# Attention score banks: the first query tile's scores move beside the second tile's, and the waits on score maxima change

A Trainium2 kernel in raw Bass, reviewed for correctness before it was run.

## The reference

~~~python
import numpy as np
import jax
import jax.numpy as jnp
def _softmax(x, axis=-1):
    return jax.nn.softmax(x, axis=axis)
def _gelu(x):
    return jax.nn.gelu(x, approximate=True)
def _silu(x):
    return jax.nn.silu(x)
def _sigmoid(x):
    return jax.nn.sigmoid(x)
def _layernorm(x, axis=-1, eps=1e-05):
    m = jnp.mean(x, axis=axis, keepdims=True)
    v = jnp.var(x, axis=axis, keepdims=True)
    return (x - m) / jnp.sqrt(v + eps)
def _scatter_add(tgt, idx, src, axis=0):
    return tgt.at[idx].add(src)
def _segment_sum(src, seg, n):
    return jax.ops.segment_sum(src, seg, n)
kernel_name = 'mk_macaron_d1_jaxref_r8_08ded8'
def setup_inputs(seed: int=0):
    np.random.seed(seed)
    _w = jnp.asarray
    def _L0_attn_setup():
        import jax, jax.numpy as jnp
        import numpy as np
        B, SQ, HIDDEN = (2, 256, 256)
        HEADS, GROUPS, KVC = (16, 4, 128)
        HPG = HEADS // GROUPS
        LAYER_INDEX = 1
        SCALE = KVC ** (-0.5)
        key = jax.random.key(seed)
        k1, k2, k3, k4 = jax.random.split(key, 4)
        return {'x': jax.random.normal(k1, (B, SQ, HIDDEN), jnp.float32), 'w_q': jax.random.normal(k2, (HIDDEN, HEADS * KVC), jnp.float32) * 0.02, 'w_kv': jax.random.normal(k3, (HIDDEN, 2 * GROUPS * KVC), jnp.float32) * 0.02, 'w_dense': jax.random.normal(k4, (HEADS * KVC, HIDDEN), jnp.float32) * 0.02}
    _L0_attn_in = _L0_attn_setup()
    def _L0_ffn_setup():
        import jax, jax.numpy as jnp
        import numpy as np
        MIN_EXPERTS = 2
        NEG_INF = -1000000000.0
        def _l2norm(x, axis):
            return x / jnp.maximum(jnp.linalg.norm(x, axis=axis, keepdims=True), 1e-12)
        def _ste(x):
            return x + jax.lax.stop_gradient((x > 0).astype(x.dtype) - x)
        def _forward(hidden_states, sim_matrix, gates, q_proj, k_proj, v_proj, o_proj):
            B, T, C = hidden_states.shape
            E = gates.shape[0]
            H = q_proj.shape[-1]
            x = hidden_states.reshape(B * T, C)
            logits = _l2norm(x, -1) @ _l2norm(sim_matrix, 0) - jax.nn.sigmoid(gates)
            gated = jax.nn.relu(logits)
            mask = _ste(gated)
            inactive = jnp.sum(mask, axis=1) == 0
            fb_idx = jax.lax.top_k(logits, MIN_EXPERTS)[1]
            fb_mask = jnp.max(jax.nn.one_hot(fb_idx, E, dtype=mask.dtype), axis=1)
            mask = jnp.where(inactive[:, None] & (fb_mask > 0), jnp.ones_like(mask), mask)
            masked_logits = jnp.where(mask > 0, gated, jnp.full_like(gated, NEG_INF))
            probs = jax.nn.softmax(masked_logits, axis=-1)
            w = probs * (mask > 0)
            def mix(proj):
                pe = jnp.einsum('nc,ech->neh', x, proj)
                return jnp.einsum('ne,neh->nh', w, pe).reshape(B, T, H)
            q, k, v = (mix(q_proj), mix(k_proj), mix(v_proj))
            scale = 1.0 / jnp.sqrt(jnp.asarray(H, dtype=q.dtype))
            scores = jnp.einsum('bqh,bkh->bqk', q, k) * scale
            causal = jnp.tril(jnp.ones((T, T), dtype=bool))
            scores = jnp.where(causal[None], scores, jnp.full_like(scores, NEG_INF))
            attn = jax.nn.softmax(scores, axis=-1)
            ao = jnp.einsum('bqk,bkh->bqh', attn, v).reshape(B * T, H)
            wa = jnp.einsum('ne,nh->enh', w, ao)
            out = jnp.einsum('enh,ehc->nc', wa, o_proj)
            return out.reshape(B, T, C)
        key = jax.random.key(seed)
        ks = jax.random.split(key, 6)
        B, T, C, H, E = (4, 256, 256, 128, 16)
        xavier_qkv = float(np.sqrt(2.0 / (C + H)))
        return {'hidden_states': jax.random.normal(ks[0], (B, T, C), dtype=jnp.float32), 'sim_matrix': jax.random.normal(ks[1], (C, E), dtype=jnp.float32), 'gates': jnp.full((E,), -6.0, dtype=jnp.float32), 'q_proj': jax.random.normal(ks[2], (E, C, H), dtype=jnp.float32) * xavier_qkv, 'k_proj': jax.random.normal(ks[3], (E, C, H), dtype=jnp.float32) * xavier_qkv, 'v_proj': jax.random.normal(ks[4], (E, C, H), dtype=jnp.float32) * xavier_qkv, 'o_proj': jax.random.normal(ks[5], (E, H, C), dtype=jnp.float32) * xavier_qkv}
    _L0_ffn_in = _L0_ffn_setup()
    _d = {'L0_attn_x': _L0_attn_in['x'], 'L0_attn_w_q': _L0_attn_in['w_q'], 'L0_attn_w_kv': _L0_attn_in['w_kv'], 'L0_attn_w_dense': _L0_attn_in['w_dense'], 'L0_ffn_sim_matrix': _L0_ffn_in['sim_matrix'], 'L0_ffn_gates': _L0_ffn_in['gates'], 'L0_ffn_q_proj': _L0_ffn_in['q_proj'], 'L0_ffn_k_proj': _L0_ffn_in['k_proj'], 'L0_ffn_v_proj': _L0_ffn_in['v_proj'], 'L0_ffn_o_proj': _L0_ffn_in['o_proj']}
    _x0 = _d['L0_attn_x']
    _d['L0_attn_x'] = jax.random.normal(jax.random.fold_in(jax.random.key(seed), 1), (8, 512, 256), dtype=_x0.dtype)
    del _x0
    return _d
def reference(L0_attn_x, L0_attn_w_q, L0_attn_w_kv, L0_attn_w_dense, L0_ffn_sim_matrix, L0_ffn_gates, L0_ffn_q_proj, L0_ffn_k_proj, L0_ffn_v_proj, L0_ffn_o_proj):
    def _L0_attn_ref(x, w_q, w_kv, w_dense):
        import jax, jax.numpy as jnp
        import numpy as np
        B, SQ, HIDDEN = (2, 256, 256)
        HEADS, GROUPS, KVC = (16, 4, 128)
        HPG = HEADS // GROUPS
        LAYER_INDEX = 1
        SCALE = KVC ** (-0.5)
        b, sq, _ = x.shape
        sk = sq
        q = jnp.einsum('bsh,he->bse', x, w_q).reshape(b, sq, GROUPS, HPG, KVC)
        kv = jnp.einsum('bsh,he->bse', x, w_kv)
        k, v = jnp.split(kv, 2, axis=-1)
        k = k.reshape(b, sk, GROUPS, KVC)
        v = v.reshape(b, sk, GROUPS, KVC)
        scores = jnp.einsum('bqgpd,bkgd->bgqpk', q, k) * (SCALE / LAYER_INDEX)
        scores = scores.astype(jnp.float32) * LAYER_INDEX
        causal = jnp.arange(sq)[:, None] >= jnp.arange(sk)[None, :]
        scores = jnp.where(causal[None, None, :, None, :], scores, -jnp.inf)
        probs = jax.nn.softmax(scores, axis=-1).astype(x.dtype)
        ctx = jnp.einsum('bgqpk,bkgd->bqgpd', probs, v).reshape(b, sq, HEADS * KVC)
        return jnp.einsum('bse,eh->bsh', ctx, w_dense)
    def _L0_ffn_ref(hidden_states, sim_matrix, gates, q_proj, k_proj, v_proj, o_proj):
        import jax, jax.numpy as jnp
        import numpy as np
        MIN_EXPERTS = 2
        NEG_INF = -1000000000.0
        def _l2norm(x, axis):
            return x / jnp.maximum(jnp.linalg.norm(x, axis=axis, keepdims=True), 1e-12)
        def _ste(x):
            return x + jax.lax.stop_gradient((x > 0).astype(x.dtype) - x)
        def _forward(hidden_states, sim_matrix, gates, q_proj, k_proj, v_proj, o_proj):
            B, T, C = hidden_states.shape
            E = gates.shape[0]
            H = q_proj.shape[-1]
            x = hidden_states.reshape(B * T, C)
            logits = _l2norm(x, -1) @ _l2norm(sim_matrix, 0) - jax.nn.sigmoid(gates)
            gated = jax.nn.relu(logits)
            mask = _ste(gated)
            inactive = jnp.sum(mask, axis=1) == 0
            fb_idx = jax.lax.top_k(logits, MIN_EXPERTS)[1]
            fb_mask = jnp.max(jax.nn.one_hot(fb_idx, E, dtype=mask.dtype), axis=1)
            mask = jnp.where(inactive[:, None] & (fb_mask > 0), jnp.ones_like(mask), mask)
            masked_logits = jnp.where(mask > 0, gated, jnp.full_like(gated, NEG_INF))
            probs = jax.nn.softmax(masked_logits, axis=-1)
            w = probs * (mask > 0)
            def mix(proj):
                pe = jnp.einsum('nc,ech->neh', x, proj)
                return jnp.einsum('ne,neh->nh', w, pe).reshape(B, T, H)
            q, k, v = (mix(q_proj), mix(k_proj), mix(v_proj))
            scale = 1.0 / jnp.sqrt(jnp.asarray(H, dtype=q.dtype))
            scores = jnp.einsum('bqh,bkh->bqk', q, k) * scale
            causal = jnp.tril(jnp.ones((T, T), dtype=bool))
            scores = jnp.where(causal[None], scores, jnp.full_like(scores, NEG_INF))
            attn = jax.nn.softmax(scores, axis=-1)
            ao = jnp.einsum('bqk,bkh->bqh', attn, v).reshape(B * T, H)
            wa = jnp.einsum('ne,nh->enh', w, ao)
            out = jnp.einsum('enh,ehc->nc', wa, o_proj)
            return out.reshape(B, T, C)
        return _forward(hidden_states, sim_matrix, gates, q_proj, k_proj, v_proj, o_proj)
    x = L0_attn_x
    x = x + 0.5 * _L0_ffn_ref(_layernorm(x, axis=-1), L0_ffn_sim_matrix, L0_ffn_gates, L0_ffn_q_proj, L0_ffn_k_proj, L0_ffn_v_proj, L0_ffn_o_proj)
    x = x + _L0_attn_ref(_layernorm(x, axis=-1), L0_attn_w_q, L0_attn_w_kv, L0_attn_w_dense)
    x = x + 0.5 * _L0_ffn_ref(_layernorm(x, axis=-1), L0_ffn_sim_matrix, L0_ffn_gates, L0_ffn_q_proj, L0_ffn_k_proj, L0_ffn_v_proj, L0_ffn_o_proj)
    return x
_drawn_inputs = setup_inputs
def setup_inputs(seed=0):
    import zlib
    import numpy as np
    out = dict(_drawn_inputs(seed))
    spreads = {'L0_ffn_gates': (-6.0, 0.6)}
    factors = {'L0_attn_w_q': 8.0,
     'L0_ffn_sim_matrix': 3.716,
     'L0_ffn_q_proj': 8.0,
     'L0_ffn_k_proj': 8.0,
     'L0_ffn_v_proj': 3.191,
     'L0_ffn_o_proj': 3.233}
    for name, (base, spread) in spreads.items():
        noise = np.random.default_rng([zlib.crc32(name.encode()), seed]).standard_normal(out[name].shape)
        drawn = base * np.exp(spread * noise) if base else spread * noise
        out[name] = jnp.asarray(drawn.astype(out[name].dtype))
    for name, factor in factors.items():
        out[name] = (out[name] * factor).astype(out[name].dtype)
    return out
~~~

## The kernel before

This version passed the check below.

Parts that the change does not touch are left out, as marked.

~~~python
import math
from contextlib import ExitStack
import concourse.bass as bass
from concourse import mybir
ALU = mybir.AluOpType
ACT = mybir.ActivationFunctionType
AX = mybir.AxisListType
F32 = mybir.dt.float32
F32R = mybir.dt.float32r
BF16 = mybir.dt.bfloat16
F16 = mybir.dt.float16
P = 128
B, SEQ, C = 8, 512, 256
CK = C // P
QT = SEQ // P
TILES = B * QT
E, H = 16, 128
HEADS, GROUPS, D = 16, 4, 128
PER = HEADS // GROUPS
LN_EPS = 1e-5
NORM_MIN = 1e-12
SCALE = float(H) ** -0.5
MASKED = -1e30
BIGGEST = 3e38
QKV = 3 * H
OG = E // 2
WIDE = QKV + 2 * E
RING = 4
STAGE_MIX, MIX_IN_FLIGHT = 10, 4
STAGE_OUT, OUT_IN_FLIGHT = 4, 2
AHEAD = 3
LATE_OUT = 7
EARLY_LO = (14, 15)
ON_POOL = (5, 7, 13)
# ... lines 35 to 47 left out
HL = 2
K_COLS = GROUPS * D
Q_COLS = 1024
EARLY = 8
LATE = 4
class AttentionWeights:
    def __init__(self, nc, ctx, w_q, w_kv, w_dense):
# ... lines 55 to 62 left out
        self.loaded = [ctx.enter_context(nc.semaphore(f"aw_loaded{i}")) for i in range(EARLY)]
        self.hi = ctx.enter_context(nc.semaphore("aw_hi"))
        self.lo = ctx.enter_context(nc.semaphore("aw_lo"))
        self.lo_pool = ctx.enter_context(nc.semaphore("aw_lo_pool"))
# ... lines 67 to 71 left out
    def place(self, nc, at, small):
# ... lines 73 to 79 left out
        for name, shape in self.shapes().items():
            size = 4 * math.prod(shape[1:])
            if name != "kT":
                self.early[name] = nc.alloc_sbuf_tensor_at(f"early_{name}", shape, F32R, offset=at)
            at += size
            self.end[name] = at
    def parts(self, n, dst=None, stage=None):
        _, name, k, col, width = self.pieces[n]
        dst = self.early[name] if dst is None else dst
        stage = self.raw[n] if n < EARLY else stage[:, (n - EARLY) % (LATE - 1)]
        return stage[:, 0:width], dst[:, 0, k, col:col + width], dst[:, 1, k, col:col + width]
    def wait_loaded(self, eng, n):
        eng.wait_ge(self.loaded[n % EARLY], 16 * (n // EARLY + 1))
    def split_hi(self, act, n, dst=None, stage=None):
        raw, hi, _ = self.parts(n, dst, stage)
        self.wait_loaded(act, n)
        act.activation(hi, raw, ACT.Copy).then_inc(self.hi, 1)
    def split_lo(self, dve, n):
        raw, hi, lo = self.parts(n)
        dve.wait_ge(self.hi, n + 1)
        dve.tensor_tensor(lo, raw, as_f32(hi), ALU.subtract).then_inc(self.lo, 1)
    def split_lo_pool(self, pool, n, dst=None, stage=None):
        raw, hi, lo = self.parts(n, dst, stage)
        pool.wait_ge(self.hi, n + 1)
        pool.tensor_tensor(lo, raw, as_f32(hi), ALU.subtract).then_inc(self.lo_pool, 1)
class Constants:
    def __init__(self, nc, ctx, m):
        def sb(n, shape):
            return ctx.enter_context(nc.sbuf_tensor(n, shape, F32))
        def sem(n):
            return ctx.enter_context(nc.semaphore(n))
# ... lines 111 to 139 left out
    def inverse_norm(self, pool):
        pool.wait_ge(self.copied, 1)
        pool.tensor_scalar(self.norm[:], self.norm[:], NORM_MIN ** 2, None, ALU.max).then_inc(self.clamped, 1)
        pool.wait_ge(self.clamped, 1)
        pool.tensor_tensor(self.rnorm[:], self.norm[:], self.m.power[:, 0:E], ALU.pow).then_inc(self.powered, 1)
# ... lines 145 to 153 left out
    def sigmoids(self, dve):
        dve.wait_ge(self.gexp, 1)
        dve.tensor_scalar(self.gate[:], self.gate[:], 1.0, None, ALU.add).then_inc(self.gsum, 1)
        dve.wait_ge(self.gsum, 1)
        dve.reciprocal(self.m.sig[:], self.gate[:]).then_inc(self.gsum, 1)
# ... lines 159 to 193 left out
def ffn(nc, m, name, aw, sim_matrix, gates, q_proj, k_proj, v_proj, o_proj, x_in, out):
    with ExitStack() as ctx:
        def sb(n, shape, dt=F32):
            return ctx.enter_context(nc.sbuf_tensor(f"{name}_{n}", shape, dt))
        def ps(n):
            return ctx.enter_context(nc.psum_tensor(f"{name}_{n}", [P, 512], F32))
        def sem(n):
            return ctx.enter_context(nc.semaphore(f"{name}_{n}"))
# ... lines 202 to 246 left out
        qkv = sb("qkv", [P, QKV])
        qT = sb("qT", [P, 2, P], F32R)
        kT = sb("kT", [P, QT, 2, P], F32R)
        v = sb("v", [P, QT, 2, H], F32R)
        s_bias = sb("score_bias", [P, 1])
# ... lines 252 to 261 left out
        tr = ps("transposes")
        sc = ps("scores")
        pt = ps("probs_av")
        const = Constants(nc, ctx, m) if aw else None
# ... lines 266 to 288 left out
        NORMED = TILES + QT if aw else TILES
# ... lines 290 to 322 left out
        def _(sp):
# ... lines 324 to 362 left out
            if aw:
                for n in range(EARLY):
# ... lines 365 to 369 left out
                    if n == EARLY - 2:
                        last_tile_past(sp, aw.second_end)
                    src, _, _, _, width = aw.pieces[n]
                    raw = aw.parts(n)[0]
                    sp.dma_start(raw, src).then_inc(aw.loaded[n % EARLY], 16)
            if out is not None:
                out_rows = out.rearrange("b (t p) c -> b p t c", p=P)
# ... lines 377 to 382 left out
        def _(pe):
# ... lines 384 to 406 left out
            def mix_first(T, t):
# ... lines 408 to 414 left out
                for k in range(CK):
                    for h, wh in ((0, 0), (0, 1), (1, 0)):
                        moving = mix_half(0, 1)[:, k] if wh else gate_columns(slice(0, WIDE))[:, k]
                        width = QKV if wh else WIDE
                        last = pe.matmul(head[:, 0:width], yT[:, t % 2, h, k * P:(k + 1) * P], moving,
                                         start=(n == 0), stop=(n == 3 * CK - 1))
                        n += 1
# ... lines 422 to 440 left out
            def scores(T, t):
                n = (t + 1) * P
                pe.wait_ge(qk_hi, T + 1)
                pe.wait_ge(qk_lo, T + 1)
                out_ap = sc[:, 0:n].rearrange("p (j k) -> p j k", k=P)
                for i, (h, kh) in enumerate(((0, 0), (1, 0), (0, 1))):
                    last = pe.matmul(out_ap, qT[:, h], kT[:, 0:t + 1, kh], start=(i == 0), stop=(i == 2))
                last.then_inc(scores_ready, 1)
            def transpose_probs(T, t):
# ... lines 450 to 490 left out
            if const:
                const.sums(pe, sc[:, 0:E], odd[:, 0, 0:P])
                pe.wait_ge(const.filled, 8)
            transpose_y(0, 0)
# ... lines 495 to 497 left out
        def _(dve):
# ... lines 499 to 522 left out
            def gate_dot(T, t):
                dve.wait_ge(head_ready, T + 1)
                dve.tensor_copy(dot[:], head[:, QKV + E:WIDE]).then_inc(logit_done, 1)
                dve.wait_ge(logit_done, 3 * T + 1)
                dve.tensor_tensor(dot[:], head[:, QKV:QKV + E], dot[:], ALU.add).then_inc(dot_read, 1)
            def gate_logit(T, t):
                dve.wait_ge(dot_read, T + 1)
# ... lines 530 to 533 left out
            def gate_top(T, t):
                dve.wait_ge(logit_done, 3 * T + 2)
                settle(dve)
                dve.max(top[:], logit[:]).then_inc(top_done, 1)
            def gate_key_top(T, t):
                dve.wait_ge(pool_gate, 9 * T + 6)
                settle(dve)
                dve.max(key_top[:], key[:]).then_inc(key_top_done, 1)
            def gate_kept(T, t):
                dve.wait_ge(pool_gate, 9 * T + 9)
                dve.wait_ge(g_exp_done, T + 1)
                dve.tensor_tensor(g_kept[:], g_exp[:], chosen[:], ALU.mult).then_inc(kept_done, 1)
            def gate_sum(T, t):
                dve.wait_ge(kept_done, T + 1)
                dve.tensor_reduce(g_sum[:], g_kept[:], AX.X, ALU.add).then_inc(logit_done, 1)
            def gate_rsum(T, t):
                dve.wait_ge(logit_done, 3 * T + 3)
# ... lines 551 to 554 left out
            def sum_mix(T, t, e):
# ... lines 556 to 569 left out
                else:
                    dve.scalar_tensor_tensor(into, bank[:, 0:QKV], w[:, t, e:e + 1], into,
                                             ALU.mult, ALU.add).then_inc(mix_done, 1)
            def sum_output(T, t, g, bank):
                dve.wait_ge(out_ready, OG * T + g + 1)
# ... lines 575 to 580 left out
                wt = w_out[:, t % 2]
                dve.scalar_tensor_tensor(x, bank[:, 0:C], wt[:, 2 * g:2 * g + 1], x, ALU.mult, ALU.add)
                if g == 0:
                    dve.tensor_scalar(odd[:, t % 2], bank[:, C:2 * C], wt[:, 1:2], None, ALU.mult).then_inc(out_done, 1)
                else:
                    dve.scalar_tensor_tensor(odd[:, t % 2], bank[:, C:2 * C], wt[:, 2 * g + 1:2 * g + 2], odd[:, t % 2],
                                             ALU.mult, ALU.add).then_inc(out_done, 1)
            def split_qk(T, t):
                dve.wait_ge(qk_hi, T + 1)
                dve.tensor_tensor(qT[:, 1], tr[:, 0:P], as_f32(qT[:, 0]), ALU.subtract)
                dve.tensor_tensor(kT[:, t, 1], tr[:, P:2 * P], as_f32(kT[:, t, 0]), ALU.subtract).then_inc(qk_lo, 1)
            def score_max(T, t):
                n = (t + 1) * P
                dve.wait_ge(scores_ready, T + 1)
                reach(dve, pt_tr, T)
                settle(dve)
                dve.tensor_tensor_reduce(prob[:, 0:n], sc[:, 0:n], m.causal[:, SEQ - n:], -SCALE, BIGGEST,
                                         ALU.add, ALU.min, s_bias[:]).then_inc(sbias_done, 1)
            def split_probs(T, t):
                n = (t + 1) * P
# ... lines 601 to 609 left out
            def sum_av(T, t):
# ... lines 611 to 613 left out
                dve.wait_ge(av_half_done, T + 1)
                dve.tensor_tensor(av[:], pt[:, 0:P], av_half[:], ALU.add).then_inc(av_done, 1)
            def split_weights(n):
                if n in ON_POOL:
                    return
                raw, hi, lo = weight_halves(n)
                hi_done(dve, n)
                dve.tensor_tensor(lo, raw, as_f32(hi), ALU.subtract).then_inc(w_lo, 1)
            def slot(T, t):
                nxt, prev, nn = (t + 1) % QT, (t + 3) % QT, (t + 2) % QT
# ... lines 624 to 676 left out
            if const:
                const.copy_sums(dve, sc[:, 0:E])
                const.sigmoids(dve)
            ln_apply(0, 0)
# ... lines 681 to 701 left out
        def _(act):
# ... lines 703 to 710 left out
            def split_qk(T, t):
                act.wait_ge(qk_tr, T + 1)
                act.activation(qT[:, 0], tr[:, 0:P], ACT.Copy)
                act.activation(kT[:, t, 0], tr[:, P:2 * P], ACT.Copy).then_inc(qk_hi, 1)
            def gate_exp(T, t):
                act.wait_ge(pool_gate, 9 * T + 3)
# ... lines 717 to 728 left out
            def split_weights(n):
                raw, hi, lo = weight_halves(n)
                staged(act, n)
                if n == E:
                    split_done(act, E - 1)
                    split_done(act, ON_POOL[-1])
                act.activation(hi, raw, ACT.Copy).then_inc(w_hi, 1)
            def slot(T, t):
                for e in range(E):
# ... lines 738 to 770 left out
        def _(pool):
            def ln_rstd(T, t):
                pool.wait_ge(mv_done, T + 1)
                reach(pool, rstd_done, T)
                settle(pool)
                pool.tensor_scalar(var_eps[:], mv[:, t % 2, 1:2], LN_EPS, None, ALU.add).then_inc(var_done, 1)
                pool.wait_ge(var_done, T + 1)
                reach(pool, y_done, T - 1)
                pool.tensor_tensor(rstd[:, t % 2:t % 2 + 1], var_eps[:], m.power[:, 0:1], ALU.pow).then_inc(rstd_done, 1)
            def y_rnorm(T, t):
                pool.wait_ge(ss_done, T + 1)
                reach(pool, rn_done, T)
                settle(pool)
                pool.tensor_scalar(y_ss_min[:], y_ss[:, t % 2:t % 2 + 1], NORM_MIN ** 2, None, ALU.max).then_inc(ss_min_done, 1)
                pool.wait_ge(ss_min_done, T + 1)
                reach(pool, logit_done, 3 * (T - 2) + 2)
                pool.tensor_tensor(y_rn[:, t % 2:t % 2 + 1], y_ss_min[:], m.power[:, 0:1], ALU.pow).then_inc(rn_done, 1)
            def gate_choice(T, t):
# ... lines 789 to 793 left out
                pool.tensor_scalar(idle[:], top[:, 0:1], 0.0, None, ALU.is_le).then_inc(pool_gate, 1)
                pool.tensor_scalar(neg_max[:], top[:, 0:1], 0.0, -1.0, ALU.max, ALU.mult).then_inc(pool_gate, 1)
                pool.tensor_scalar(gated[:], logit[:], 0.0, None, ALU.max).then_inc(pool_gate, 1)
                pool.tensor_scalar(at_second[:], logit[:], top[:, 1:2], None, ALU.is_ge)
                pool.tensor_scalar(at_first[:], logit[:], top[:, 0:1], None, ALU.is_ge).then_inc(pool_gate, 1)
                pool.wait_ge(pool_gate, n + 4)
                pool.tensor_tensor(at_rank[:], at_second[:], m.rank[:], ALU.mult).then_inc(pool_gate, 1)
                pool.wait_ge(pool_gate, n + 5)
                pool.tensor_tensor(key[:], at_rank[:], at_first[:], ALU.add).then_inc(pool_gate, 1)
                pool.tensor_scalar(active[:], logit[:], 0.0, None, ALU.is_gt).then_inc(pool_gate, 1)
            def gate_chosen(T, t):
# ... lines 805 to 809 left out
                pool.wait_ge(pool_gate, n + 8)
                pool.tensor_tensor(chosen[:], fallback[:], active[:], ALU.add).then_inc(pool_gate, 1)
            def merge_qkv(T, t):
                a = acc[:, t % 2]
                pool.wait_ge(mix_done, E * T + E)
                reach(pool, qk_tr, T)
                pool.tensor_tensor(qkv[:, 0:2 * H], a[:, 0, 0:2 * H], a[:, 1, 0:2 * H], ALU.add).then_inc(merged, 1)
                reach(pool, v_lo, T)
                pool.tensor_tensor(qkv[:, 2 * H:], a[:, 0, 2 * H:], a[:, 1, 2 * H:], ALU.add).then_inc(merged, 1)
            def split_v(T, t):
                pool.wait_ge(merged, 2 * T + 2)
# ... lines 821 to 830 left out
            def merge_x(T, t):
                pool.wait_ge(out_done, OG * T + OG)
                x = tile_of(m.x, T)
                pool.tensor_tensor(x, x, odd[:, t % 2], ALU.add).then_inc(x_merged, 1)
            def split_weights(n):
                raw, hi, lo = weight_halves(n)
                hi_done(pool, n)
                pool.tensor_tensor(lo, raw, as_f32(hi), ALU.subtract).then_inc(w_lo_pool, 1)
            def slot(T, t):
                nxt, prev, nn = (t + 1) % QT, (t + 3) % QT, (t + 2) % QT
# ... lines 841 to 878 left out
PAIR_STEP = 4 * P
LONG_COLS = 14 * P
SHORT_COLS = 6 * P
LAST_LAG = 4
PROB_SCALE = 2.0 ** 15
PROB_AT = (0, P, 3 * P, 6 * P)
PROB_COLS = 10 * P
# ... lines 886 to 894 left out
PROLOGUE = [("z", 0), ("z", 1), ("q", 0), ("k", 0)]
NEXT_ITEM = [("z", 0), ("z", 1), ("q", 0), ("k", 0)]
USES = [(h, place, what) for h in range(HEADS) for place, what in sorted(projections(h).items())]
ITEM_USES = len(USES)
# ... lines 899 to 906 left out
def attention_slots(slot):
# ... lines 908 to 913 left out
    return run
def turn_of(i):
    return QT - 1 - i
def unit(b, h, lag):
# ... lines 918 to 922 left out
def attention(nc, m, aw):
    with ExitStack() as ctx:
        def sb(n, shape, dt=F32):
            return ctx.enter_context(nc.sbuf_tensor(f"attn_{n}", shape, dt))
        def ps(n):
            return ctx.enter_context(nc.psum_tensor(f"attn_{n}", [P, 512], F32))
        def sem(n):
            return ctx.enter_context(nc.semaphore(f"attn_{n}"))
        kT_at = nc.sbuf_base
        kT = nc.alloc_sbuf_tensor_at("attn_kT", [P, GROUPS, HL, SEQ], F32R, offset=kT_at)
        sb("early_space", [P, aw.words()])
        wk, wv, wq = aw.early["wk"], aw.early["wv"], aw.early["wq"]
# ... lines 935 to 941 left out
        v = sb("v", [P, QT, HL, K_COLS], F32R)
        qT = sb("qT", [P, 2, HL, SEQ], F32R)
        s_bias = sb("score_neg_max", [P, 2, QT])
        p_sum = sb("prob_sum", [P, 2, QT])
        p_rsum = sb("prob_rsum", [P, 2, QT])
        expo = sb("exponentials", [P, PROB_COLS])
        p_factor = sb("prob_factor", [P, 2, QT])
        prob = sb("probs", [P, HL * PROB_COLS], F16)
# ... lines 950 to 955 left out
        pj = [ps(f"projections{i}") for i in range(2)]
        sc = [ps(f"scores{i}") for i in range(QT - 1)]
        cx = ps("ctx")
        dn = [ps("dense0"), ps("dense1")]
        stats_done, mv_done, var_done, rstd_done, z_done = sem("stats"), sem("mv"), sem("var_eps"), sem("rstd"), sem("z")
        pj_ready, pj_hi, pj_lo = sem("pj_ready"), sem("pj_hi"), sem("pj_lo")
        s_summed = sem("s_summed")
        s_ready, s_max, e_done, r_done = sem("s_ready"), sem("s_max"), sem("exp"), sem("rsum")
        p_hi, p_lo = sem("prob_hi"), sem("prob_lo")
        t_landed = [sem(f"turned{i}") for i in range(QT // 2)]
        long_cast, short_cast = sem("long_probsT"), sem("short_probsT")
        c_ready, c_hi, c_lo = sem("c_ready"), sem("c_hi"), sem("c_lo")
        d_ready, x_added = sem("d_ready"), sem("x_added")
        block = ctx.enter_context(nc.Block())
        def use_halves(n, what):
            bank = pj[n % 2]
            if what[0] == "z":
                at = slice(what[1] * 2 * P, (what[1] + 1) * 2 * P)
                return bank[:].rearrange("p (k n) -> p k n", k=CK), zT[:, 0, :, at], zT[:, 1, :, at]
            if what[0] == "q":
                return bank[:], qT[:, what[1] % 2, 0], qT[:, what[1] % 2, 1]
            if what[0] == "k":
                return bank[:], kT[:, what[1], 0], kT[:, what[1], 1]
            pair, j = what[1:]
            at = slice(pair * 2 * D, (pair + 1) * 2 * D)
            return bank[:, 0:2 * D], v[:, j, 0, at], v[:, j, 1, at]
        def prob_halves(i):
            at = HL * PROB_AT[i]
            return prob[:, at:at + HL * (i + 1) * P]
        def prob_half(half, i):
            return prob_halves(i).rearrange("p (j h k) -> p j h k", h=HL, k=P)[:, :, half]
        def pair_of(i):
            return i // 2
        def pair_columns(pair):
            at, to = HL * PROB_AT[2 * pair], HL * (PROB_AT[2 * pair + 1] + (2 * pair + 2) * P)
            return prob[:, at:to]
        def turned(n, pair):
            return turned_long[:, n % 2] if pair else turned_short[:, n % 3]
        def landed(n, i):
            at = HL * (PROB_AT[i] - PROB_AT[i // 2 * 2])
            return turned(n, pair_of(i))[:, at:at + HL * (i + 1) * P]
        def cast(n, i):
            blocks = (pT_long if pair_of(i) else pT_short)[:].rearrange("p h (b q) -> p b h q", q=P)
            first = n % 2 + (0 if i % 2 else 2)
            return blocks[:, first:first + 4 * i + 1:4]
        def in_tail(n):
            return n >= B * HEADS - LAST_LAG
        def ctx_bank(n):
            return pj[0] if in_tail(n) and n % 2 else cx
        def ctx_half(n, half):
            return zT[:, half, 0] if in_tail(n) and n % 2 else cT[:, half]
        def scores_bank(i):
            return sc[turn_of(i) % (QT - 1)]
        def done_of(n, i):
            return QT * n + turn_of(i) + 1
        def has_projection(b, h, what):
            return not (isinstance(b, int) and (b == B or (b == B - 1 and h >= 14 and what in NEXT_ITEM)))
        @block.sync
        def _(sp):
            for n in range(EARLY, EARLY + LATE):
                if n == EARLY + LATE - 1:
                    sp.wait_ge(aw.lo_pool, EARLY - 2 + 1)
                sp.dma_start(aw.parts(n, wd, stage)[0].rearrange("p (h c) -> p h c", c=C),
                             aw.pieces[n][0]).then_inc(aw.loaded[n % EARLY], 16)
            for n in range(B * HEADS):
                for pair in (1, 0):
                    sp.wait_ge(p_lo, done_of(n, 2 * pair))
                    if pair:
                        reach(sp, long_cast, 2 * (n - 1))
                    else:
                        reach(sp, short_cast, 2 * (n - 2))
                    sp.dma_start_transpose(turned(n, pair).rearrange("p (j q) -> p j q", q=P),
                                           pair_columns(pair)).then_inc(t_landed[pair], 16)
        @block.tensor
        def _(pe):
            def product(out_ap, stationary, moving, first, last):
                for n, (a, c) in enumerate(((0, 0), (1, 0), (0, 1))):
                    mm = pe.matmul(out_ap, stationary(a), moving(c), start=first and n == 0, stop=last and n == 2,
                                   skip_group_check=True)
                return mm
            def project(b, n, what):
                reach(pe, pj_lo, n - 1)
                bank = pj[n % 2]
                if what[0] == "z":
                    for t in (2 * what[1], 2 * what[1] + 1):
                        reach(pe, z_done, (b - 1) * QT + t + 1)
                        rows = z if b else aw.z0
                        for k in range(CK):
                            at = (k * 2 + t % 2) * P
                            mm = pe.transpose(bank[:, at:at + P], rows[:, t, k * P:(k + 1) * P], m.ident[:])
                elif what[0] in "qk":
                    pe.wait_ge(pj_lo, use_of(b, ("z", 1)) + 1)
                    w, col = (wq, what[1] * D) if what[0] == "q" else (wk, what[1] * D)
                    for k in range(CK):
                        mm = product(bank[:], lambda a: w[:, a, k, col:col + D], lambda c: zT[:, c, k], k == 0, k == CK - 1)
                else:
                    pair, j = what[1:]
                    for k in range(CK):
                        mm = product(bank[:, 0:2 * D], lambda a: zT[:, a, k, j * P:(j + 1) * P],
                                     lambda c: wv[:, c, k, pair * 2 * D:(pair + 1) * 2 * D], k == 0, k == CK - 1)
                mm.then_inc(pj_ready, 1)
            def scores(u, i):
                b, h, n = u
                if i == QT - 1:
                    pe.wait_ge(pj_lo, use_of(b, ("q", h)) + 1)
                    pe.wait_ge(pj_lo, use_of(b, ("k", h // PER)) + 1)
                reach(pe, s_max, done_of(n, QT - 1) if i == 0 else done_of(n - 1, 0 if i == QT - 1 else i))
                if i == 0:
                    both = scores_bank(0)[:, 0:2 * P].rearrange("p (c k) -> p c k", k=P)
                    pe.matmul(both, qT[:, h % 2, 0, 0:P], kT[:, h // PER, :, 0:P], start=True, stop=False,
                              skip_group_check=True)
                    pe.matmul(scores_bank(0)[:, 0:P], qT[:, h % 2, 1, 0:P], kT[:, h // PER, 0, 0:P], start=False,
                              stop=True, skip_group_check=True).then_inc(s_ready, 1)
                    return
                width = (i + 1) * P
                product(scores_bank(i)[:, 0:width], lambda a: qT[:, h % 2, a, i * P:(i + 1) * P],
                        lambda c: kT[:, h // PER, c, 0:width], True, True).then_inc(s_ready, 1)
            def attend(u):
                b, h, n = u
                long = h % 2 == 0
                pe.wait_ge(long_cast if long else short_cast, 2 * (n // 2 * 2 + 2))
                if h == 0:
                    pe.wait_ge(pj_lo, use_of(b, ("v", 0, QT - 1)) + 1)
                if h == HEADS // 2:
                    pe.wait_ge(pj_lo, use_of(b, ("v", 1, QT - 1)) + 1)
                reach(pe, c_lo, n - 1 if in_tail(n) else n)
                if in_tail(n):
                    pe.wait_ge(pj_lo, use_index(B - 1, HEADS - 2, "B") + 1)
                g = h // PER
                buffer, blocks = (pT_long, QT) if long else (pT_short, 2)
                for j in range(blocks):
                    width = 4 * P if j < blocks - 1 else 2 * P
                    mm = product(ctx_bank(n)[:, 0:width], lambda a: v[:, j, a, g * D:(g + 1) * D],
                                 lambda c: buffer[:, c, j * PAIR_STEP:j * PAIR_STEP + width], j == 0, j == blocks - 1)
                mm.then_inc(c_ready, 1)
            def dense(u, member):
                b, h, n = u
                half, first = 1 - h % 2, h // 2 * 2
                if member == 0:
                    pe.wait_ge(c_lo, n + 1)
                if n == 0:
                    pe.wait_ge(aw.lo_pool, EARLY - 2 + LATE)
                if first == 0 and member == 0:
                    reach(pe, x_added, 2 * b - half)
                for t in range(2):
                    at = (member + (0 if t else 2)) * P
                    row = (first + member) * C
                    mm = product(dn[half][:, t * C:(t + 1) * C], lambda a: ctx_half(n, a)[:, at:at + P],
                                 lambda c: wd[:, c, 0, row:row + C], first + member == 0 and t == 0,
                                 first + member == HEADS - 1)
                if first + member == HEADS - 1:
                    mm.then_inc(d_ready, 1)
            def slot(b, h):
                now, last = unit(b, h, 0), unit(b, h, LAST_LAG)
                def place(p):
                    what = projections(h).get(p)
                    if what and has_projection(b, h, what):
# ... lines 1113 to 1120 left out
                    scores(now, 1)
                    scores(now, 0)
                place("C")
                done = last if b < B else unit(b, h, LAST_LAG + 1) if h else None
                if done:
                    dense(done, 0)
                place("D")
                if done:
                    dense(done, 1)
                place("E")
                place("F")
                if b == B and h == LAST_LAG - 1:
                    dense(last, 0)
                    dense(last, 1)
            for n, what in enumerate(PROLOGUE):
                project(0, n, what)
            attention_slots(slot)(pe)
        @block.vector
        def _(dve):
            def layer_norm(b, t):
                T = (b - 1) * QT + t
                dve.bn_stats(stats[:, t], tile_of(m.x, b * QT + t)).then_inc(stats_done, 1)
                dve.wait_ge(stats_done, T + 1)
                reach(dve, var_done, T - QT + 1)
                settle(dve)
                dve.bn_aggr(mv[:, t], stats[:, t]).then_inc(mv_done, 1)
            def layer_norm_apply(b, t):
                T = (b - 1) * QT + t
                dve.wait_ge(rstd_done, T + 1)
                if b > 1:
                    dve.wait_ge(pj_ready, use_of(b - 1, ("z", t // 2)) + 1)
                dve.tensor_scalar(z[:, t], tile_of(m.x, b * QT + t), mv[:, t, 0:1], rstd[:, t:t + 1],
                                  ALU.subtract, ALU.mult).then_inc(z_done, 1)
            def split(n, what):
                raw, hi, lo = use_halves(n, what)
                dve.wait_ge(pj_hi, n + 1)
                if what[0] == "q":
                    dve.scalar_tensor_tensor(lo, raw, SCALE, as_f32(hi), ALU.mult, ALU.subtract).then_inc(pj_lo, 1)
                else:
                    dve.tensor_tensor(lo, raw, as_f32(hi), ALU.subtract).then_inc(pj_lo, 1)
            def score_max(u, i):
                _, h, n = u
                dve.wait_ge(s_ready, QT * n + turn_of(i) + 1)
                reach(dve, p_lo, done_of(n - 1, i))
                at, width = PROB_AT[i], (i + 1) * P
                raw = scores_bank(i)[:, 0:width]
                row = m.causal[:, SEQ - width:]
                if i == 0:
                    dve.tensor_tensor(expo[:, 0:P], scores_bank(0)[:, P:2 * P], row, ALU.add).then_inc(s_summed, 1)
                    dve.wait_ge(s_summed, n + 1)
                    row = expo[:, 0:P]
                settle(dve)
                dve.tensor_tensor_reduce(expo[:, at:at + width], raw, row,
                                         -1.0, BIGGEST, ALU.add, ALU.min,
                                         s_bias[:, h % 2, i:i + 1]).then_inc(s_max, 1)
            def prob_rsum(u, i):
                _, h, n = u
                dve.wait_ge(e_done, done_of(n, i))
                half = slice(i, i + 2)
                dve.reciprocal(p_rsum[:, h % 2, half], p_sum[:, h % 2, half]).then_inc(r_done, 1)
                dve.wait_ge(r_done, 4 * n + 3 - i)
                dve.tensor_scalar(p_factor[:, h % 2, half], p_rsum[:, h % 2, half], PROB_SCALE, None,
                                  ALU.mult).then_inc(r_done, 1)
            def split_probs(u, i):
                _, h, n = u
                dve.wait_ge(p_hi, done_of(n, i))
                at, width = PROB_AT[i], (i + 1) * P
                dve.scalar_tensor_tensor(prob_half(1, i), expo[:, at:at + width].rearrange("p (j k) -> p j k", k=P),
                                         p_factor[:, h % 2, i:i + 1], prob_half(0, i),
                                         ALU.mult, ALU.subtract).then_inc(p_lo, 1)
            def split_context(u):
                _, h, n = u
                dve.wait_ge(c_hi, n + 1)
                dve.scalar_tensor_tensor(ctx_half(n, 1), ctx_bank(n)[:], 1.0 / PROB_SCALE, as_f32(ctx_half(n, 0)),
                                         ALU.mult, ALU.subtract).then_inc(c_lo, 1)
            def add_to_x(b, half):
                dve.wait_ge(d_ready, 2 * b + 2 - half)
                x = m.x[:, b * QT + 2 * half:b * QT + 2 * half + 2, :].rearrange("p t c -> p (t c)")
                dve.tensor_tensor(x, x, dn[half][:], ALU.add).then_inc(x_added, 1)
            def slot(b, h):
                now, prev, last = unit(b, h, 0), unit(b, h, 1), unit(b, h, LAST_LAG)
                def place(p):
                    what = projections(h).get(p)
                    if what and has_projection(b, h, what):
                        split(use_index(b, h, p), what)
                if prev:
                    prob_rsum(prev, 0)
                    for i in reversed(range(QT)):
                        split_probs(prev, i)
                if now:
                    score_max(now, 3)
                if last:
                    split_context(last)
                if now:
# ... lines 1215 to 1237 left out
        def _(act):
            def split(n, what):
                raw, hi, _ = use_halves(n, what)
                act.wait_ge(pj_ready, n + 1)
                act.activation(hi, raw, ACT.Copy, scale=SCALE if what[0] == "q" else 1.0).then_inc(pj_hi, 1)
            def exponential(u, i):
                _, h, n = u
                act.wait_ge(s_max, done_of(n, i))
                at, width = PROB_AT[i], (i + 1) * P
                act.activation(expo[:, at:at + width], expo[:, at:at + width], ACT.Exp, bias=s_bias[:, h % 2, i:i + 1],
                               scale=-1.0, accum_out=p_sum[:, h % 2, i:i + 1]).then_inc(e_done, 1)
            def split_probs(u, i):
                _, h, n = u
                act.wait_ge(r_done, 4 * n + 4 - i // 2 * 2)
                reach(act, t_landed[pair_of(i)], 16 * n)
                at, width = PROB_AT[i], (i + 1) * P
                act.activation(prob_half(0, i), expo[:, at:at + width].rearrange("p (j k) -> p j k", k=P), ACT.Copy,
                               scale=p_factor[:, h % 2, i:i + 1]).then_inc(p_hi, 1)
            def split_context(u):
# ... lines 1257 to 1289 left out
        def _(pool):
            def ln_rstd(b, t):
                T = (b - 1) * QT + t
                pool.wait_ge(mv_done, T + 1)
                reach(pool, rstd_done, T - QT + 1)
                settle(pool)
                pool.tensor_scalar(var_eps[:, t:t + 1], mv[:, t, 1:2], LN_EPS, None, ALU.add).then_inc(var_done, 1)
                pool.wait_ge(var_done, T + 1)
                reach(pool, z_done, T - QT + 1)
# ... lines 1299 to 1305 left out
            def slot(b, h):
# ... lines 1307 to 1312 left out
                if long and long[2] + 1 < B * HEADS:
                    pool.wait_ge(p_lo, done_of(long[2] + 1, 0))
                if short and h % 2 == 0:
                    cast_turned(short, 1)
# ... lines 1317 to 1326 left out
def program(nc, inputs, out):
    x_in, w_q, w_kv, w_dense, sim_matrix, gates, q_proj, k_proj, v_proj, o_proj = inputs
    with ExitStack() as ctx:
        def sb(n, shape, dt=F32):
            return ctx.enter_context(nc.sbuf_tensor(n, shape, dt))
# ... lines 1332 to 1340 left out
        m.mix_loaded = [ctx.enter_context(nc.semaphore(f"mix_loaded{i}")) for i in range(MIX_IN_FLIGHT)]
        m.out_loaded = [ctx.enter_context(nc.semaphore(f"out_loaded{i}")) for i in range(OUT_IN_FLIGHT)]
        m.w_hi, m.w_lo, m.w_lo_pool = [ctx.enter_context(nc.semaphore(n)) for n in ("w_hi", "w_lo", "w_lo_pool")]
# ... lines 1344 to 1347 left out
_INS = ["L0_attn_x", "L0_attn_w_q", "L0_attn_w_kv", "L0_attn_w_dense", "L0_ffn_sim_matrix", "L0_ffn_gates",
        "L0_ffn_q_proj", "L0_ffn_k_proj", "L0_ffn_v_proj", "L0_ffn_o_proj"]
def kernel(**inputs):
# ... lines 1351 to 1353 left out
    from concourse.bass_utils import run_bass_kernel_spmd as _run
    nc = _bacc.Bacc("TRN2", target_bir_lowering=False, num_devices=1)
    arrays, args = {}, []
    for name in _INS:
        a = _np.ascontiguousarray(inputs[name])
        arrays[f"in_{name}_dram"] = a
        args.append(nc.dram_tensor(f"in_{name}_dram", a.shape, _mybir.dt.from_np(a.dtype), kind="ExternalInput").ap())
    out = nc.dram_tensor("out_0_dram", (B, SEQ, C), F32, kind="ExternalOutput").ap()
# ... lines 1362 to 1365 left out
~~~

## The change

Three PSUM banks hold the scores of four query tiles, so tile 0 used to share the bank of tile 3 and had to wait for that tile's maximum. The change puts tile 0 into the upper 256 columns of tile 1's bank, which tile 1 leaves free. Tile 1's opening matmul clears the written-bits of the whole bank, so tile 0 starts with `start=False` and needs no wait of its own. Tile 3 of the next head then waits only for its own previous maximum, which lets TensorE run further ahead of VectorE.

~~~diff
--- before.py
+++ after.py
@@ -1004,9 +1004,12 @@
             return pj[0] if in_tail(n) and n % 2 else cx
         def ctx_half(n, half):
             return zT[:, half, 0] if in_tail(n) and n % 2 else cT[:, half]
         def scores_bank(i):
-            return sc[turn_of(i) % (QT - 1)]
+            return sc[turn_of(max(i, 1))]
+        def scores_at(i, first, last):
+            at = 0 if i else 2 * P
+            return scores_bank(i)[:, at + first:at + last]
         def done_of(n, i):
             return QT * n + turn_of(i) + 1
         def has_projection(b, h, what):
             return not (isinstance(b, int) and (b == B or (b == B - 1 and h >= 14 and what in NEXT_ITEM)))
@@ -1058,14 +1061,15 @@
                 b, h, n = u
                 if i == QT - 1:
                     pe.wait_ge(pj_lo, use_of(b, ("q", h)) + 1)
                     pe.wait_ge(pj_lo, use_of(b, ("k", h // PER)) + 1)
-                reach(pe, s_max, done_of(n, QT - 1) if i == 0 else done_of(n - 1, 0 if i == QT - 1 else i))
-                if i == 0:
-                    both = scores_bank(0)[:, 0:2 * P].rearrange("p (c k) -> p c k", k=P)
-                    pe.matmul(both, qT[:, h % 2, 0, 0:P], kT[:, h // PER, :, 0:P], start=True, stop=False,
+                if i:
+                    reach(pe, s_max, done_of(n - 1, i if i > 1 else 0))
+                else:
+                    both = scores_at(0, 0, 2 * P).rearrange("p (c k) -> p c k", k=P)
+                    pe.matmul(both, qT[:, h % 2, 0, 0:P], kT[:, h // PER, :, 0:P], start=False, stop=False,
                               skip_group_check=True)
-                    pe.matmul(scores_bank(0)[:, 0:P], qT[:, h % 2, 1, 0:P], kT[:, h // PER, 0, 0:P], start=False,
+                    pe.matmul(scores_at(0, 0, P), qT[:, h % 2, 1, 0:P], kT[:, h // PER, 0, 0:P], start=False,
                               stop=True, skip_group_check=True).then_inc(s_ready, 1)
                     return
                 width = (i + 1) * P
                 product(scores_bank(i)[:, 0:width], lambda a: qT[:, h % 2, a, i * P:(i + 1) * P],
@@ -1162,12 +1166,12 @@
                 _, h, n = u
                 dve.wait_ge(s_ready, QT * n + turn_of(i) + 1)
                 reach(dve, p_lo, done_of(n - 1, i))
                 at, width = PROB_AT[i], (i + 1) * P
-                raw = scores_bank(i)[:, 0:width]
+                raw = scores_at(i, 0, width)
                 row = m.causal[:, SEQ - width:]
                 if i == 0:
-                    dve.tensor_tensor(expo[:, 0:P], scores_bank(0)[:, P:2 * P], row, ALU.add).then_inc(s_summed, 1)
+                    dve.tensor_tensor(expo[:, 0:P], scores_at(0, P, 2 * P), row, ALU.add).then_inc(s_summed, 1)
                     dve.wait_ge(s_summed, n + 1)
                     row = expo[:, 0:P]
                 settle(dve)
                 dve.tensor_tensor_reduce(expo[:, at:at + width], raw, row,
~~~

## The check

The check is the build for the chip, then a run in the instruction-level simulator with its race detector on. The run must end, and the outputs must be finite and agree with the reference within bounds. The ways it can end:

A. it passes
B. a data race: two accesses to the same memory (SBUF, PSUM or DRAM) that nothing orders, a PSUM bank conflict among them
C. a semaphore race: a wait that different increments can meet, or an increment or clear that is not ordered with a wait and can change what the wait sees
D. deadlock or hang: instructions wait on each other for ever, whether the build finds the cycle, the simulator stops, or the run times out
E. NaN or inf turns up in an output or on the way
F. wrong values: finite, but they differ from the reference by more than the check allows
G. a read of memory that was never written or still holds another tile's data, or an access out of bounds
H. the build refuses the kernel: no space, an operand or instruction that the hardware rules do not allow, or a check of the builder such as low-precision accumulation
I. the chip stops the program with an error

## The review, before the run

**Bank map.** `turn_of(i)` is 3 − i, so `sc[turn_of(max(i, 1))]` gives tile 3 → bank 0, tile 2 → bank 1, and tiles 1 and 0 → bank 2. Tile 1 uses columns 0–255. `scores_at(0, 0, 2 * P)` is 256–511, `scores_at(0, 0, P)` is 256–383 and `scores_at(0, P, 2 * P)` is 384–511. Nothing overlaps by bytes or leaves the bank.

**Written-bits.** PE issues `scores(now, 1)` directly before `scores(now, 0)`. Tile 1's `product(..., True, True)` has `start=True` on its first matmul. The Trainium skill's PSUM page says such a matmul clears the bits of the whole 2 KiB bank over the quadrants it writes, here all four. Tile 0's first matmul therefore overwrites 256–511, and its second adds into 256–383. The passing `dense` uses the same idiom: only `t == 0` of the first member starts, and the other 256 columns rely on the clear, even for later batches. Every matmul here has `skip_group_check=True`. Values should be right.

**Reuse across heads.** `done_of(n, i)` is 4n + turn + 1, and `s_max` rises once per tile in the order 3, 2, 1, 0.
- Tile 3 waits for 4(n−1)+1, its own last read of bank 0. Bank 0 is no longer used by tile 0, so this suffices.
- Tile 2 waits for 4(n−1)+2.
- Tile 1 waits for `done_of(n - 1, 0)` = 4n, so both readers of bank 2 are finished before the clear.
- Tile 0 follows tile 1 on the same engine. Across heads, bank 2 is safe.

**Within a head: the place that deserves the least trust.** Tile 1's last matmul does `then_inc(s_ready, 1)`, taking it to 4n+3. VectorE's `score_max(u, 1)` waits for exactly `QT * n + turn_of(1) + 1` = 4n+3, then reads bank 2, columns 0–255, on all 128 partitions. PE meanwhile goes straight on to tile 0's two matmuls, writing columns 256–511 of the same bank and quadrants.

Nothing orders that read against those writes. Their increment to 4n+4 is awaited only by `score_max(u, 0)`, and the old wait `done_of(n, QT - 1)` is gone. Even that old wait would not have covered tile 1's read.

The same PSUM page says a TensorE write and a VectorE read collide by bank and quadrant even at disjoint columns, and that waits must guard the bank. The pattern repeats for all 128 heads. VectorE may often lag: tile 0's 384 columns need roughly 160 ns on a warm array. A lag is not an ordering, though. A detector working by happens-before at bank granularity reports it at the first head. One comparing bytes only would pass it.

The visible attention banks elsewhere are handed over whole: `pj` by `pj_lo`, `dn` by `x_added`, `cx` by `c_lo`. The old `sc` scheme did the same. No visible passing code shows PE writing a bank that another engine may be reading.

**Deadlock.** The new waits are no stronger than before. Previously tile 3 already waited for 4n, before tile 1. `score_max(n, 0)` needs only matmuls issued earlier. Safe.

**Lost transitive ordering.** `qT` and `kT` are read by PE and rewritten after a later `pj_ready` in PE order. `expo` is guarded by `p_lo` and `s_max`, and the `pj`, `cx` and `dn` banks have their own semaphores. None of these relied on the removed wait.

**Semaphores.** `s_ready` and `s_max` each keep one producer and four increments per head, and neither is cleared. Safe.

**Operands.** Tile 0's `tensor_tensor` and the `tensor_tensor_reduce` each take one PSUM input and one SBUF input. Shapes are unchanged. Every column read has been written. The arithmetic is that of the old version.

Chances: A 0.32, B 0.59, C 0.01, D 0.01, E 0.01, F 0.03, G 0.01, H 0.02, I 0.00

Forecast: B

## The result

The version failed with a data race.

~~~text
PsumBankConflict: PSUM bank conflict (core 0): DVE READ(attn_scores2) and the earlier PE WRITE(attn_scores2) both use PSUM bank 4, partitions 0-31, and nothing orders them: the earlier instruction is PE instruction #4343 and engine DVE is only synchronized with PE instructions through #4341. Two engines may not access one 2048-byte PSUM bank within the same 32-partition quadrant at the same time, reads included and whether or not their bytes overlap (here partitions 0-127 on PE and 0-127 on DVE): the bank is one single-ported RAM per partition and the hardware does not arbitrate. On trn2 the NEFF runs to completion and NRT reports TRAINIUM_NC_ERROR_TYPE_PSUM_COLLISION (NRT_EXEC_COMPLETED_WITH_ERR, code 1004), a colliding read can return corrupted data and a colliding Activation or DVE write is mostly dropped; measured for every pairing of a PE write, an Activation read or write and a DVE read or write in one block, clean across quadrants and across banks. Order the two with a semaphore wait, or put them on different banks. (neuron-cc's scheduler fences such pairs, in a pass concourse does not run; Tile serializes the accesses to each PSUM bank.)
Prior Instruction I-13262 :  PE Matmult out=[dt.float32@attn_scores2_set+256:[[512, 128], [1, 128]]] in=[dt.float32r@attn_kT_12442_set:[[4096, 128], [1, 128]], dt.float32r@attn_qT_set+512:[[2048, 128], [1, 128]]] start_tensor_calc=False stop_tensor_calc=True tile_size=(128, 128) tile_position=(0, 0)  update:S[attn_s_ready]++1
Current Instruction I-20222 : DVE TENSOR_TENSOR_REDUCE_ADD_MIN out=[dt.float32@attn_exponentials_set+128:[[1280, 128], [1, 256]], dt.float32@attn_score_neg_max_set+1:[[8, 128], [1, 1]]] in=[dt.float32@attn_scores2_set:[[512, 128], [1, 256]], dt.bfloat16@causal_row_set+256:[[512, 128], [1, 256]], 300000000000000000000000000000000000000, -1] isa_opcode=174 verify=True op_name=TENSOR_TENSOR_REDUCE_ADD_MIN rd1_en=True subdim=0 shape=CustomDveShape.TTSS imm2=0.0 row=1 perf_max=0 stateful=False 
~~~

## The repair

A later version passed the same check. Against the failing version:

~~~diff
--- before.py
+++ after.py
@@ -1158,19 +1158,19 @@
             def split(n, what):
                 raw, hi, lo = use_halves(n, what)
                 dve.wait_ge(pj_hi, n + 1)
                 if what[0] == "q":
                     dve.scalar_tensor_tensor(lo, raw, SCALE, as_f32(hi), ALU.mult, ALU.subtract).then_inc(pj_lo, 1)
                 else:
                     dve.tensor_tensor(lo, raw, as_f32(hi), ALU.subtract).then_inc(pj_lo, 1)
             def score_max(u, i):
                 _, h, n = u
-                dve.wait_ge(s_ready, QT * n + turn_of(i) + 1)
+                dve.wait_ge(s_ready, QT * n + turn_of(i if i > 1 else 0) + 1)
                 reach(dve, p_lo, done_of(n - 1, i))
                 at, width = PROB_AT[i], (i + 1) * P
                 raw = scores_at(i, 0, width)
                 row = m.causal[:, SEQ - width:]
                 if i == 0:
                     dve.tensor_tensor(expo[:, 0:P], scores_at(0, P, 2 * P), row, ALU.add).then_inc(s_summed, 1)
                     dve.wait_ge(s_summed, n + 1)
                     row = expo[:, 0:P]
                 settle(dve)
~~~

## Why

**The lines.** The change sends tiles 1 and 0 to one PSUM bank, `return sc[turn_of(max(i, 1))]`, which is `sc[2]` for both. Tile 1 has columns 0–255 and tile 0 has 256–511. The wait in `score_max` still reads `dve.wait_ge(s_ready, QT * n + turn_of(i) + 1)`. That wait was enough while tile 1 had `sc[2]` to itself.

**The order of events.** `s_ready` rises once per tile in the order 3, 2, 1, 0, so in head n it passes 4n+1 to 4n+4.
- PE issues `scores(now, 1)`, whose last matmul raises `s_ready` to 4n+3.
- PE goes straight on to `scores(now, 0)`, two matmuls into columns 256–511 of the same bank. No wait stands before them.
- VectorE's `score_max(u, 1)` waits for 4n + 2 + 1 = 4n+3 and reads columns 0–255. It is ordered after tile 1's last matmul and after nothing later on PE.

**The message.** The PE instruction writes `attn_scores2_set+256`, 128 wide, with `start_tensor_calc=False stop_tensor_calc=True`. That is tile 0's second matmul. The VectorE instruction writes 256 elements at `attn_exponentials_set+128`, which is `PROB_AT[1]` with tile 1's width.

VectorE is synchronized through PE #4341 and the write is #4343. This fits tile 1's last matmul as #4341 and tile 0's two as #4342 and #4343. The byte ranges do not meet; the checker objects to the shared bank and quadrants.

The offsets narrow the head. `attn_score_neg_max_set+1` is (h % 2)·4 + 1, so h is even. `attn_kT_12442_set` carries no offset, so h // 4 is 0. By these offsets the head is 0 or 2 of some batch item.

**The repair.** One line changes: `dve.wait_ge(s_ready, QT * n + turn_of(i if i > 1 else 0) + 1)`. For tile 1, `turn_of(0) + 1` is 4, so the wait becomes 4n+4. Tile 0's second matmul raises that value, and matmuls complete in program order. Both matmuls of tile 0 have therefore finished before VectorE first reads the bank. For tiles 3, 2 and 0 the value is as before.

This cures the fault: the two accesses are now ordered by a semaphore attached to the matmul. No deadlock follows, because tile 0's matmuls wait for nothing that `score_max(u, 1)` produces.

In the other direction the failing version was already sound. Tile 1 of head n waits in `reach(pe, s_max, done_of(n - 1, i if i > 1 else 0))` for 4n, which comes after head n−1's last read of the bank.

**What has nothing to do with it.** The repaired version keeps `start=False` on tile 0's first matmul, the column layout of `scores_at` and the new waits on PE, and it passes. The removed wait is not the cause either: it asked only for `done_of(n, QT - 1)`, tile 3's maximum at 4n+1, while tile 1's read raises `s_max` to 4n+3. Restoring it would leave the conflict (not run). Making PE's tile 0 wait for `s_max` at 4n+3 would also order the pair, at the cost of holding PE back (not run; the omitted lines of VectorE's `slot` would have to be checked for a deadlock).

**Not settled.** No run shows what the later wait costs in time.

## On a chip

Yes, that is to be expected where the two streams overlap in time (not run). The Trainium skill's page on PSUM reports, as measured on trn2, that a TensorE write and a VectorE read of one bank and quadrant collide even at disjoint columns: the run ends with status 1004 and the read mostly returns wrong data, here tile 1's scores. How often the overlap would occur in this kernel is not run; if VectorE lags far enough, a given head escapes.

## The review in hindsight

The review named both the cause and the letter. The deciding step was to put the awaited value beside what PE does next: `score_max(u, 1)` waits for "exactly" 4n+3, and "PE meanwhile goes straight on to tile 0's two matmuls". It then asked what awaits 4n+4 and found only `score_max(u, 0)`. It judged the pair by bank and quadrant rather than by columns, as the tool did.

It also saw that the removed wait was not the missing protection: "Even that old wait would not have covered tile 1's read." The repair bears this out, since it leaves that wait removed. Clearing the `start=False` idiom by comparison with `dense` was right as well; the repaired version keeps it and passes.

There is one small flaw. "roughly 160 ns" takes one column per cycle for float32r operands, which nothing shown states. The verdict does not rest on it, because the review itself says a lag is not an ordering. The 0.32 left for a pass came from doubt whether the detector compares banks or bytes, which the kernel's code could not settle, though ending B of the check names a PSUM bank conflict.

## What to carry to other kernels

When two results are packed into one PSUM bank, disjoint columns are not enough: every read by another engine must be ordered by a semaphore against every matmul into that bank in the quadrants it reads, not just against the matmuls into its own columns. Here the reader was made to wait for the last matmul into the bank. After such a move, list all writers and readers of the bank again and recompute each wait's value, including waits the change did not touch. Check both directions, producer to reader and reader to the next overwrite; here only the first was missing.
